# A change to a kernel

A Trainium2 kernel in raw Bass. Each change is traced through the code before it is run; then its result is given, and at the end why.

## The inputs

The reference program's inputs, by name, type and shape:

~~~text
x: float32 [16, 100, 128]
ctx_1024: float32 [16, 1444, 128]
mask_BxSxS2_ik0: int32 [16, 100, 1444]
mask_Bx1x1xS2_ik0: int32 [16, 1, 1, 1444]
L0_xattn_W: float32 [128, 128]
L0_xattn_b: float32 [128]
L0_ffn_routers: float32 [4, 128, 16]
L0_ffn_W1: float32 [16, 128, 512]
L0_ffn_W2: float32 [16, 512, 128]
L1_xattn_wq: float32 [128, 128]
L1_xattn_bq: float32 [128]
L1_xattn_wk: float32 [128, 128]
L1_xattn_bk: float32 [128]
L1_xattn_wv: float32 [128, 128]
L1_xattn_bv: float32 [128]
L1_xattn_wo: float32 [128, 128]
L1_xattn_bo: float32 [128]
L1_ffn_W_r: float32 [128, 128]
L1_ffn_W_k: float32 [128, 128]
L1_ffn_W_v: float32 [128, 128]
L1_ffn_mu_r: float32 [128]
L1_ffn_mu_k: float32 [128]
L2_xattn_wq: float32 [128, 128]
L2_xattn_bq: float32 [128]
L2_xattn_wk: float32 [128, 128]
L2_xattn_bk: float32 [128]
L2_xattn_wv: float32 [128, 128]
L2_xattn_bv: float32 [128]
L2_xattn_wo: float32 [128, 128]
L2_xattn_bo: float32 [128]
L2_ffn_router_w: float32 [128, 64]
L2_ffn_router_b: float32 [64]
L2_ffn_w1: float32 [64, 128, 32]
L2_ffn_b1: float32 [64, 32]
L2_ffn_w2: float32 [64, 32, 128]
L2_ffn_b2: float32 [64, 128]
L2_ffn_sw1: float32 [2, 128, 256]
L2_ffn_sb1: float32 [2, 256]
L2_ffn_sw2: float32 [2, 256, 128]
L2_ffn_sb2: float32 [2, 128]
L3_xattn_Wq: float32 [128, 128]
L3_xattn_bq: float32 [128]
L3_xattn_Wkv: float32 [128, 256]
L3_xattn_bkv: float32 [256]
L3_xattn_Wproj: float32 [128, 128]
L3_xattn_bproj: float32 [128]
L3_xattn_gq: float32 [8]
L3_xattn_gk: float32 [8]
L3_ffn_Wg: float32 [128, 8]
L3_ffn_W1: float32 [8, 128, 512]
L3_ffn_b1: float32 [8, 512]
L3_ffn_W2: float32 [8, 512, 128]
L3_ffn_b2: float32 [8, 128]
~~~

## The kernel

This version passes the check below. Parts that the changes do not touch are left out, as marked.

~~~python
from contextlib import ExitStack
import concourse.bass as bass
from concourse import mybir
F32 = mybir.dt.float32
F32R = mybir.dt.float32r
I32 = mybir.dt.int32
U32 = mybir.dt.uint32
ALU = mybir.AluOpType
ACT = mybir.ActivationFunctionType
X = mybir.AxisListType.X
B, SQ, D = 16, 100, 128
SK = 1444
NT = B * SQ
KT = (SK + 127) // 128
KLAST = SK - 128 * (KT - 1)
H, HD = 16, 8
GH = 4
GROUPS = H // GH
GQ = GH * SQ
TG = 4
BG = B // TG
NTG = NT // TG
# ... lines 23 to 40 left out
    def __init__(self, eng, sem, per=0):
        self.eng, self.sem, self.per, self.base, self.n = eng, sem, per, 0, 0
# ... lines 43 to 45 left out
    def done(self, ins):
        ins.then_inc(self.sem, 1)
        self.n += 1
        self.eng.wait_ge(self.sem, self.base + self.n)
class Scope:
# ... lines 51 to 61 left out
    def sb(self, name, shape, dtype=F32):
        return self.stack.enter_context(self.nc.sbuf_tensor(f"{self.tag}_{name}", shape, dtype))
# ... lines 64 to 68 left out
    def sems(self, names):
        return [self.sem(n) for n in names.split()]
# ... lines 71 to 75 left out
        block = c.block()
        @block.sync
        def _(sp):
            sp.dma_start(k.x[:, :, :], ins["x"].rearrange("b q d -> q b d")).then_inc(x_in, 16)
            sp.wait_ge(x_in, 16)
# ... lines 81 to 112 left out
        def _(dve):
            dve.wait_ge(made, 1)
            ch = Chain(dve, made)
            ch.n = 1
            ch.done(dve.tensor_reduce(k.groupmask[:, :], k.headmask[:, :].rearrange("p (g j) -> p j g", j=GH), X, ALU.add))
            ch.done(dve.tensor_reduce(k.first[:, :], k.inhead[:, :, :], X, ALU.add))
            ch.done(dve.tensor_scalar(k.negident[:, :], k.ident[0:H, 0:H], -1.0, None, ALU.mult))
def layernorm(nc, k, tag, rows_to=None, loads=None):
    with Scope(nc, tag) as c:
# ... lines 122 to 128 left out
        block = c.block()
        if loads is not None:
            @block.sync
            def _(sp):
                loads(sp)
        @block.vector
        def _(dve):
            ch = Chain(dve, step)
            for h, s in enumerate(halves):
                ch.done(dve.tensor_reduce(total[:, s], k.x[:, s, :], X, ALU.add))
                ch.done(dve.tensor_scalar(mean[:, s], total[:, s], 1.0 / D, None, ALU.mult))
                dve.tensor_tensor(centred[:, s, :], k.x[:, s, :],
                                  mean[:, s].unsqueeze(2).to_broadcast([SQ, B // 2, D]), ALU.subtract).then_inc(centred_ready, 1)
            for h, s in enumerate(halves):
                dve.wait_ge(squared, h + 1)
                ch.done(dve.tensor_reduce(spread[:, s], square[:, s, :], X, ALU.add))
                dve.tensor_scalar(var[:, s], spread[:, s], 1.0 / D, 1e-5, ALU.mult, ALU.add).then_inc(var_ready, 1)
            for h, s in enumerate(halves):
                dve.wait_ge(std_ready, h + 1)
                ch.done(dve.reciprocal(inv[:, s], std[:, s]))
                for g in range(h * TG // 2, (h + 1) * TG // 2):
                    s = slice(g * BG, (g + 1) * BG)
                    dve.tensor_tensor(square[:, s, :], centred[:, s, :],
                                      inv[:, s].unsqueeze(2).to_broadcast([SQ, BG, D]), ALU.mult).then_inc(xn_ready, 1)
        @block.tensor
        def _(pe):
            for g in range(TG):
                pe.wait_ge(xn_ready, g + 1)
                for j in range(BG):
                    last = pe.transpose(turned[:, g, j * SQ:(j + 1) * SQ], square[:, g * BG + j, :], k.ident[0:SQ, 0:SQ])
                last.then_inc(turned_ready, 1)
        @block.scalar
        def _(act):
            act.preload_act_table(ACT.Sqrt)
            for h, s in enumerate(halves):
                act.wait_ge(centred_ready, h + 1)
                act.activation(square[:, s, :], centred[:, s, :], ACT.Square).then_inc(squared, 1)
            for h, s in enumerate(halves):
                act.wait_ge(var_ready, h + 1)
                act.activation(std[:, s], var[:, s], ACT.Sqrt).then_inc(std_ready, 1)
            for g in range(TG):
                act.wait_ge(turned_ready, g + 1)
                act.copy(k.xnT[:, g * NTG:(g + 1) * NTG], turned[:, g, 0:NTG]).then_inc(copied, 1)
def l0_attention(nc, k, m, ins):
    with Scope(nc, "l0a") as c:
        w = c.sb("w", [128, D])
        bias = c.sb("b", [128, 1])
        (w_in,) = c.sems("w_in")
        def loads(sp):
            sp.dma_start(w[:, :], ins["L0_xattn_W"]).then_inc(w_in, 16)
            sp.dma_start(bias[:, :], ins["L0_xattn_b"]).then_inc(w_in, 16)
        layernorm(nc, k, "ln0", loads=loads)
        qT = c.sb("qT", [128, B, SQ])
# ... lines 182 to 187 left out
        probs = c.sb("probs", [SQ, 2, SK])
# ... lines 189 to 193 left out
        py = c.ps("py", [128, 2, 512])
        q_made, q_kept = c.sems("q_made q_kept")
        ctxT_in = c.sems("ctxT_in0 ctxT_in1")
        ctx_in = c.sems("ctx_in0 ctx_in1")
        mask_in = c.sems("mask_in0 mask_in1")
        m_made, pooled = c.sems("m_made pooled")
        q1_ready, scored, masked, maxed, exped, turned, kept, outed, added, step = c.sems(
            "q1_ready scored masked maxed exped turned kept outed added step")
        block = c.block()
        @block.sync
        def _(sp):
            def load(b, j, again):
                if again:
                    sp.wait_ge(scored, b - 1)
                sp.dma_start(ctxT[:, j, :], ins["ctxT"][b]).then_inc(ctxT_in[j], 16)
                if again:
                    sp.wait_ge(masked, b - 1)
# ... lines 211 to 216 left out
                sp.dma_start(ctxN[0:KLAST, j, KT - 1, :], ins["ctx_1024"][b][n:SK, :]).then_inc(ctx_in[j], 16)
# ... lines 218 to 223 left out
        def _(pool):
# ... lines 225 to 235 left out
            for at in range(0, BLOCKS * 128, SQ * B):
                n = min(SQ * B, BLOCKS * 128 - at) // B * B
                pool.dma_start(m.sorted[at:at + n, :].rearrange("(q b) d -> q b d", b=B),
                               m.rows[0:n // B, :, :]).then_inc(m.cleared, 16)
            with pool.Fori(0, E0) as e:
                pool.wait_ge(scored, e + 1)
# ... lines 242 to 246 left out
        def _(pe):
# ... lines 248 to 253 left out
            def scores(b, h, j):
# ... lines 255 to 260 left out
                last.then_inc(scored, 1)
            def outputs(b, h, j):
                pe.wait_ge(exped, b + 1)
# ... lines 264 to 284 left out
        def _(act):
            act.sem_inc(kept, 2)
            def exps(b, j):
# ... lines 288 to 290 left out
                act.activation(probs[:, j, :], logits[:, j, :], ACT.Exp, bias=negmax[:, j:j + 1],
                               accum_out=total[:, j:j + 1]).then_inc(exped, 1)
            def turns(b, j):
                act.wait_ge(turned, b + 3)
                act.wait_ge(outed, b + 1)
                act.copy(probsT[:, j, 0:KT - 1, :],
                         ps[:, j, 0:128 * (KT - 1)].rearrange("p (t q) -> p t q", q=128)[:, :, 0:SQ]).then_inc(step, 1)
                act.copy(probsT[0:KLAST, j, KT - 1, :],
                         ps[0:KLAST, j, 128 * (KT - 1):128 * (KT - 1) + SQ]).then_inc(step, 1)
# ... lines 300 to 313 left out
        def _(dve):
            dve.sem_inc(added, 2)
            for g in range(TG):
                dve.wait_ge(q_made, g + 1)
                dve.tensor_scalar(qT[:, g * BG:(g + 1) * BG, :], py[:, g % 2, 0:NTG].rearrange("p (b q) -> p b q", q=SQ), bias[:, 0:1],
# ... lines 319 to 322 left out
            def maxes(b, h, j):
                dve.tensor_copy(q1[:, j, :], qT[:, b, :]).then_inc(q1_ready, 1)
                dve.wait_ge(mask_in[j], 16 * h + 16)
                dve.tensor_scalar(dropped[:, j, :], mask[:, j, :], -1.0, 1.0, ALU.mult, ALU.add).then_inc(masked, 1)
                dve.wait_ge(masked, b + 1)
                dve.wait_ge(scored, b + 1)
                dve.scalar_tensor_tensor(logits[:, j, :], dropped[:, j, :], NEG, ps[0:SQ, j, 0:SK],
                                         ALU.mult, ALU.add).then_inc(base, 1)
                dve.wait_ge(base, b + 1)
                dve.tensor_reduce(negmax[:, j:j + 1], logits[:, j, :], X, ALU.max, negate=True).then_inc(maxed, 1)
            def adds(b, j):
                dve.wait_ge(exped, b + 1)
# ... lines 335 to 350 left out
PC = 2 * (HD + 1)
VC = GROUPS * PAIRS * PC
UNITS = KT * GROUPS
SPAN = 3
SLOTS = UNITS // SPAN
# ... lines 356 to 362 stand in the diff
        self.anyvalid = o.sb("anyvalid", [128, B])
def keys_values(nc, k, store, ins):
    with Scope(nc, "kv") as c:
        w = c.sb("w", [128, 3, 2, D])
        cols = c.sb("cols", [128, 4])
        eps = c.sb("eps", [128, 1])
        maskcol = c.sb("maskcol", [128, B, KT], I32)
# ... lines 370 to 376 stand in the diff
        klog = c.sb("klog", [128, 512])
        kinv = c.sb("kinv", [128, 3, 512])
        kp = c.ps("kp", [128, 3, 512])
        vp = c.ps("vp", [128, 3, 512])
        np_ = c.ps("np", [128, 2, 512])
        w_in, mask_in = c.sems("w_in mask_in")
# ... lines 383 to 390 stand in the diff
        @block.sync
        def _(sp):
            for n in (1, 2, 3):
                sp.dma_start(w[:, n - 1, 0, :], ins[f"wk{n}"]).then_inc(w_in, 16)
                sp.dma_start(w[:, n - 1, 1, :], ins[f"wv{n}"]).then_inc(w_in, 16)
                sp.dma_start(cols[:, n - 1:n], ins[f"bk{n}"]).then_inc(w_in, 16)
            sp.dma_start(cols[:, 3:4], ins["gk3"]).then_inc(w_in, 16)
            sp.dma_start(maskcol[:, :, :], ins["keymask_cols"]).then_inc(mask_in, 16)
# ... lines 399 to 407 stand in the diff
                    sp.wait_ge(v_full, 3 * i + 3)
                    sp.dma_start(ctxT[:, b % 2, 0:SK], ins["ctxT"][b + 2]).then_inc(ctx_in[b % 2], 16)
            for j in range(2):
                sp.wait_ge(k_out[j], 16 * len(ITEMS) // 2)
            for j in range(3):
                sp.wait_ge(v_out[j], 16 * B)
        @block.tensor
        def _(pe):
            pe.wait_ge(w_in, 160)
# ... lines 417 to 426 stand in the diff
                pe.wait_ge(sq_made, 3 * b + ci + 1)
                if 3 * b + ci >= 2:
                    pe.wait_ge(n_logged, 3 * b + ci - 1)
# ... lines 430 to 436 stand in the diff
                last.then_inc(v_full, 1)
            for i, (b, n) in enumerate(ITEMS):
                if n == 1:
                    pe.wait_ge(ctx_in[b % 2], 16 * (b // 2) + 16)
                if i == 0:
                    pe.wait_ge(counted, 3)
                for ci in range(3):
                    key(i, b, n, ci)
                for ci in range(3):
                    value(i, b, n, ci)
                    if n == 3:
                        norm(b, ci)
        @block.scalar
        def _(act):
            act.preload_act_table_set("natural_log_exp_and_others")
            act.wait_ge(w_in, 160)
            def high(i, n, ci):
                a, m = KCHUNKS[ci]
# ... lines 455 to 467 stand in the diff
            def inverse(b, ci):
                a, m = KCHUNKS[ci]
                q = 3 * b + ci
                act.wait_ge(n_full, q + 1)
                if q:
                    act.wait_ge(inv_made, q)
                act.activation(klog[:, 0:m], np_[:, q % 2, 0:m], ACT.Ln, bias=eps[:, 0:1]).then_inc(n_logged, 1)
                act.wait_ge(n_logged, q + 1)
                if b:
                    act.wait_ge(normal, q - 2)
                act.activation(kinv[:, ci, 0:m], klog[:, 0:m], ACT.Exp, scale=-0.5).then_inc(inv_made, 1)
            for i, (b, n) in enumerate(ITEMS):
                for ci in range(3):
                    if n < 3:
                        high(i, n, ci)
                    else:
                        raw(i, b, ci)
                for ci in range(3):
                    if n == 1:
                        act.wait_ge(v_full, 3 * i + ci + 1)
                        if ci == 0:
                            act.wait_ge(tails, 5)
# ... lines 490 to 496 stand in the diff
        def _(dve):
            ch = Chain(dve, step)
            dve.memset(ctxT[:, 0, SK:], 0.0).then_inc(tails, 1)
            dve.memset(ctxT[:, 1, SK:], 0.0).then_inc(tails, 1)
# ... lines 501 to 504 left out
            dve.sem_inc(ones_made, 2)
            dve.wait_ge(mask_in, 16)
            ch.done(dve.tensor_scalar(store.keep[:, :, :], maskcol[:, :, :], 0, None, ALU.not_equal))
            dve.tensor_reduce(anyrow[:, :], store.keep[:, :, :], X, ALU.max).then_inc(counted, 1)
            dve.wait_ge(counted, 2)
            ch.done(dve.tensor_scalar(store.anyvalid[:, :], np_[:, 0, 0:B], 1.0, None, ALU.min))
            ch.done(dve.tensor_scalar(none[:, :], store.anyvalid[:, :], -1.0, 1.0, ALU.mult, ALU.add))
            dve.tensor_tensor(store.keep[:, :, :], store.keep[:, :, :], none[:, :].unsqueeze(2).to_broadcast([128, B, KT]),
                              ALU.max).then_inc(counted, 1)
            dve.wait_ge(counted, 3)
            dve.wait_ge(w_in, 160)
            def heads(j, ci):
                return vst[:, j, 4 * ci:4 * ci + 4, :].rearrange("p t (h e) -> p (t h) e", e=HD + 1)[:, :, 0:HD]
            for i, (b, n) in enumerate(ITEMS):
# ... lines 519 to 529 stand in the diff
                            dve.wait_ge(v_out[n - 1], 16 * b)
                        from_ = vp[:, ci, :].rearrange("p (h e) -> p h e", e=HD)
                        if n == 2:
# ... lines 533 to 555 stand in the diff
    with Scope(nc, f"a{layer}") as c:
        wq = c.sb("wq", [128, D])
        wo = c.sb("wo", [128, D])
# ... lines 559 to 565 stand in the diff
        masks_in = c.sem("masks_in")
# ... lines 567 to 575 stand in the diff
            names = ["bq", "bv"] + (["gq"] if normed else [])
            for n, name in enumerate(names):
                sp.dma_start(cols[:, n:n + 1], ins[f"{name}{layer}"]).then_inc(cols_in, 16)
            sp.dma_start(wo[:, :], ins[f"wo{layer}"]).then_inc(w_in, 16)
            sp.dma_start(bo[:, :], ins[f"bo{layer}"].partition_broadcast(SQ)).then_inc(cols_in, 16)
            for b in range(2):
                load_keys(sp, b)
# ... lines 583 to 595 stand in the diff
        bound = c.sb("bound", [1, 2])
# ... lines 597 to 605 stand in the diff
            batchrow = c.sb("batchrow", [B, GQ])
# ... lines 607 to 636 stand in the diff
                at = 32 * g + (HD + 1) * j
                sp.dma_start(wo2[at:at + HD, p, :], ins[f"wo{layer}"][h * HD:(h + 1) * HD, :]).then_inc(wo_in, 16)
            for b in range(2, B):
# ... lines 640 to 648 stand in the diff
            for g in range(TG):
                pe.matmul(score[:, g * 512:g * 512 + NTG], wq[:, :], k.xnT[:, g * NTG:(g + 1) * NTG],
                          start=True, stop=True).then_inc(q_full, 1)
            if normed:
                for g in range(TG):
                    pe.wait_ge(q_ready, g + 1)
                    pe.matmul(score[:, g * 512:g * 512 + NTG], k.blockavg[:, :],
                              qsq[:, g * NTG:(g + 1) * NTG], start=True, stop=True).then_inc(q_full, 1)
# ... lines 657 to 659 left out
            for b in range(B):
                last = pe.matmul(numer[0:1, b * H:(b + 1) * H], prod[:, b:b + 1], k.headmask[:, :], start=True, stop=True)
            last.then_inc(bound_full, 1)
            def mix(b, t):
# ... lines 664 to 667 left out
                pe.wait_ge(exped, b * SLOTS + (4 * t + 3) // SPAN + 1)
                for p in range(PAIRS):
                    for g in range(GROUPS):
                        u = 4 * t + g
                        last = pe.matmul(numer[32 * g:32 * g + PC, p * 2 * SQ:(p + 1) * 2 * SQ],
                                         v[0:rows(t), j, t, (2 * g + p) * PC:(2 * g + p + 1) * PC],
                                         probs[0:rows(t), (b * SLOTS + u // SPAN) % NP,
                                               (u % SPAN) * GQ + p * 2 * SQ:(u % SPAN) * GQ + (p + 1) * 2 * SQ],
                                         start=(t == 0 and p == 0), stop=(t == KT - 1), skip_group_check=True)
                last.then_inc(mixed, 1)
            def maxima(b):
                j = b % 2
                if b:
                    pe.wait_ge(exped, b * SLOTS)
                    pe.wait_ge(added, b - 1)
                if masked:
                    pe.wait_ge(row_ready, b + 1)
                for h in range(H):
                    pe.wait_ge(max_free, b * H + h + 1)
# ... lines 687 to 694 stand in the diff
                    last.then_inc(max_full, 1)
                pe.wait_ge(max_free, b * H + H + 2)
                pe.transpose(misc[0:H, 0:SQ], rowmax[:, :], k.ident[0:SQ, 0:SQ]).then_inc(turned, 1)
                pe.wait_ge(shift_ready, b + 1)
            def scores(b, s, shifted):
                j, n = b % 2, b * SLOTS + s
                if n >= 2:
                    pe.wait_ge(exped, n - 1)
# ... lines 703 to 710 stand in the diff
                            last = pe.matmul(to, droprows[:, t * 128:(t + 1) * 128], batchrow[:, :], start=False, stop=True)
                last.then_inc(scored, 1)
# ... lines 713 to 720 stand in the diff
                        if b < B:
                            scores(b, s, shifted)
                        for t in range(KT):
                            at = (4 * t + 3) // SPAN + 2
                            if at == s and b < B:
                                mix(b, t)
                            if at == s + SLOTS and b:
# ... lines 728 to 738 left out
            pe.wait_ge(wo_in, 16 * H)
            pe.wait_ge(cleared, 2)
# ... lines 741 to 748 left out
        def _(act):
            act.wait_ge(cols_in, COLS)
            if normed:
                steps = Chain(act, a_step)
                act.preload_act_table_set("natural_log_exp_and_others")
                act.wait_ge(q_free, 1)
# ... lines 755 to 761 stand in the diff
            for n in range(B * SLOTS):
                b, s = divmod(n, SLOTS)
                act.wait_ge(scored, n + 1)
                if n >= NP:
                    pb, ps_ = divmod(n - NP, SLOTS)
                    act.wait_ge(mixed, pb * KT + (ps_ * SPAN + SPAN - 1) // GROUPS + 1)
                act.activation(probs[:, n % NP, :].rearrange("p (g q) -> p g q", g=SPAN), slot_ps[:, n % 2, :, 0:GQ],
                               ACT.Exp, scale=HSCALE).then_inc(exped, 1)
        @block.vector
        def _(dve):
            steps = Chain(dve, d_step)
            dve.memset(wo2[:, :, :], 0.0).then_inc(cleared, 1)
            if normed:
                dve.memset(eps[:, :], 1e-6).then_inc(q_free, 1)
            dve.wait_ge(cols_in, COLS)
            for g in range(TG):
                s = slice(g * BG, (g + 1) * BG)
                dve.wait_ge(q_full, g + 1)
                steps.done(dve.tensor_scalar(qT[:, s, :], score[:, g * 512:g * 512 + NTG].rearrange("p (b q) -> p b q", q=SQ),
                                             cols[:, 0:1], None, ALU.add))
                if masked:
                    steps.done(dve.tensor_tensor(qT[:, s, :], qT[:, s, :],
                                                 store.anyvalid[:, s].unsqueeze(2).to_broadcast([128, BG, SQ]), ALU.mult))
                if normed:
                    dve.tensor_tensor(qsq[:, g * NTG:(g + 1) * NTG].rearrange("p (b q) -> p b q", q=SQ), qT[:, s, :], qT[:, s, :],
                                      ALU.mult).then_inc(q_ready, 1)
            if normed:
                for g in range(TG):
# ... lines 790 to 804 stand in the diff
            if masked:
                dve.wait_ge(masks_in, 16)
                steps.done(dve.memset(droprows[:, :], 0.0))
                steps.done(dve.tensor_scalar(droprows[:, 0:SK], maskrow[:, :], 0, None, ALU.not_equal))
                steps.done(dve.tensor_reduce(any16[:, :], droprows[:, 0:SK], X, ALU.max))
                steps.done(dve.tensor_scalar(any16[:, :], any16[:, :], -NEG, None, ALU.mult))
                steps.done(dve.tensor_scalar(droprows[:, 0:SK], droprows[:, 0:SK], -1.0, any16[:, 0:1], ALU.add, ALU.mult))
            dve.wait_ge(bound_full, 1)
            steps.done(dve.tensor_reduce(bound[:, 0:1], numer[0:1, 0:B * H], X, ALU.max))
            steps.done(dve.tensor_scalar(bound[:, 1:2], bound[:, 0:1], SAFE / HSCALE, -1.0, ALU.is_lt, ALU.mult))
            dve.memset(numer[:, :], 0.0).then_inc(numer_free, 1)
# ... lines 816 to 830 stand in the diff
                if masked:
                    dve.tensor_copy(batchrow[:, :], k.ident[0:B, b:b + 1].to_broadcast([B, GQ])).then_inc(row_ready, 1)
                for h in range(H):
                    dve.wait_ge(max_full, b * H + h + 1)
                    dve.tensor_reduce(rowmax[:, h:h + 1], score[0:SQ, (h % 2) * 1536:(h % 2) * 1536 + SK], X, ALU.max)\
                        .then_inc(max_free, 1)
                dve.wait_ge(turned, b + 1)
                dve.tensor_tensor(shift[:, :, :], misc[0:H, 0:SQ].unsqueeze(1).to_broadcast([H, H, SQ]),
                                  k.negident[:, :].unsqueeze(2).to_broadcast([H, H, SQ]), ALU.mult).then_inc(shift_ready, 1)
            def batches(shifted):
# ... lines 841 to 843 left out
                if shifted:
                    dve.sem_inc(max_free, 2)
                for b in range(B + 1):
                    if shifted and b < B:
# ... lines 848 to 850 left out
                    if b:
                        dve.wait_ge(mixed, b * KT)
# ... lines 853 to 871 left out
def softmax_rows(dve, act_done, ch, logits, top, e, total, inv, probs, exp_ready, exped, E):
    wide = lambda a: a.unsqueeze(2).to_broadcast([SQ, B, E])
    ch.done(dve.tensor_reduce(top[:, :], logits[:, :, :], X, ALU.max))
    dve.tensor_tensor(e[:, :, :], logits[:, :, :], wide(top[:, :]), ALU.subtract).then_inc(exp_ready, 1)
    dve.wait_ge(exped, act_done)
# ... lines 877 to 888 left out
def l1_ffn(nc, k, ins):
    with Scope(nc, "f1") as c:
        w = c.sb("w", [128, 3, D])
        mu = c.sb("mu", [128, 4])
        (w_in,) = c.sems("w_in")
# ... lines 894 to 904 left out
        part = c.sb("part", [SQ, B, D])
        ps = c.ps("ps", [128, TG, 512])
        pv = c.ps("pv", [128, TG, 512])
        k_full, relued, squared, r_full, gated, v_full, step = c.sems(
            "k_full relued squared r_full gated v_full step")
        block = c.block()
        @block.vector
        def _(dve):
# ... lines 913 to 920 left out
            for g in range(TG):
                dve.wait_ge(relued, g + 1)
                dve.tensor_tensor(sq_k[:, g * NTG:(g + 1) * NTG], act_k[:, g * NTG:(g + 1) * NTG],
                                  act_k[:, g * NTG:(g + 1) * NTG], ALU.mult).then_inc(squared, 1)
            for g in range(TG):
                dve.wait_ge(v_full, g + 1)
# ... lines 927 to 932 left out
        def _(pe):
            pe.wait_ge(step, 3)
            for g in range(TG):
                pe.matmul(ps[:, g, 0:NTG], w[:, 1, :], xk[:, g * BG:(g + 1) * BG, :],
                          start=True, stop=True).then_inc(k_full, 1)
# ... lines 938 to 944 left out
            for g in range(TG):
# ... lines 946 to 950 left out
                last.then_inc(v_full, 1)
        @block.scalar
        def _(act):
            for g in range(TG):
                act.wait_ge(k_full, g + 1)
                act.activation(act_k[:, g * NTG:(g + 1) * NTG], ps[:, g, 0:NTG], ACT.Relu).then_inc(relued, 1)
            for g in range(TG):
                act.wait_ge(r_full, g + 1)
                act.activation(gate[:, g * BG:(g + 1) * BG, :], ps[0:SQ, g, :].rearrange("q (b d) -> q b d", d=D),
                               ACT.Sigmoid).then_inc(gated, 1)
def l2_ffn(nc, k, ins):
    with Scope(nc, "f2") as c:
# ... lines 963 to 971 left out
        (w_in,) = c.sems("w_in")
# ... lines 973 to 979 left out
        logits, e, probs, left, chosen = (c.sb(n, [SQ, B, E2]) for n in "logits e probs left chosen".split())
# ... lines 981 to 988 left out
        py = c.ps("py", [128, 2, 512])
        (routed, exp_ready, exped, top_done, weighted, turned, weightsT_ready, own_ready,
         h_full, h_free, w_full, h_ready, scaled, y_full, y_added, step, cut, picker_in) = c.sems(
            "routed exp_ready exped top_done weighted turned weightsT own_ready h_full h_free w_full "
            "h_ready scaled y_full y_added step cut picker_in")
        block = c.block()
        CH = HC2 + SC2
        @block.sync
        def _(sp):
            sp.wait_ge(cut, 3)
            for part in range(2):
                sp.dma_start(picker[part * E2:(part + 1) * E2, :, :].bitcast(F32), picked[:, :, :]).then_inc(picker_in, 16)
        @block.gpsimd
        def _(pool):
            band = picked[:, :, :].rearrange("e c (j f) -> e (c j) f", f=H2)
            pool.memset(picked[:, :, :], 1.0).then_inc(cut, 1)
            for n, sign in enumerate((-1, 1)):
                pool.wait_ge(cut, n + 1)
                pool.affine_select(out=band, in_=band, pattern=[[sign, E2], [0, H2]], base=0, channel_multiplier=-sign,
                                   compare_op=ALU.is_ge, fill=0.0).then_inc(cut, 1)
        @block.vector
        def _(dve):
# ... lines 1011 to 1016 left out
            for b in range(B):
                dve.max(best8[:, b, :], probs[:, b, :]).then_inc(top_done, 1)
# ... lines 1019 to 1030 left out
            dve.tensor_tensor(weights[:, :, 1, :].bitcast(F32R), left[:, :, :], weights[:, :, 0, :],
                              ALU.subtract).then_inc(weighted, 1)
# ... lines 1033 to 1070 left out
        def _(pe):
# ... lines 1072 to 1093 left out
            def group(g):
# ... lines 1095 to 1107 left out
                for j in range(BG):
                    to = py[0:SQ, 0, j * D:(j + 1) * D]
# ... lines 1110 to 1129 left out
def all_experts(nc, k, experts, E, func, gates, acc):
    with Scope(nc, "f3d") as c:
# ... lines 1132 to 1135 left out
        py = c.ps("py", [128, 2, 512])
        h_full, h_ready, y_full, y_added, own_ready, step = c.sems(
            "h_full h_ready y_full y_added own_ready step")
        block = c.block()
        HALVES = E // 2
        @block.sync
        def _(sp):
            with sp.Fori(1, HALVES) as i:
                for j in range(2):
                    sp.wait_ge(y_full, TG * (2 * i + j) - TG + 2)
                    experts.load(sp, 2 * i + j, j)
# ... lines 1147 to 1183 left out
        def _(act):
            act.sem_inc(h_ready, FC)
            act.preload_act_table(func)
            def ups(e, i, j):
                act.wait_ge(w_in[j], W_IN * i + W_IN)
                for g in range(TG):
                    s = TG * e + g
                    act.wait_ge(y_full, s + 1)
                    for ci in range(FC):
                        act.wait_ge(h_full, FC * s + ci + 1)
                        act.activation(hidden[:, g % 2, ci, :], ph[:, ci, 0:NTG], func,
                                       bias=b1[:, j, ci:ci + 1]).then_inc(h_ready, 1)
            act.sem_inc(y_full, 2)
            with act.Fori(0, HALVES) as i:
                ups(2 * i, i, 0)
                ups(2 * i + 1, i, 1)
        @block.vector
        def _(dve):
            dve.sem_inc(y_added, 2)
            def adds(e, j):
                dve.tensor_copy(own[:, j, :], gates[:, :, e]).then_inc(own_ready, 1)
                dve.wait_ge(own_ready, e + 1)
                for g in range(TG):
                    s = TG * e + g
                    dve.wait_ge(y_full, s + 3)
                    for jb in range(BG):
                        b = g * BG + jb
                        dve.scalar_tensor_tensor(acc[:, b, :], py[0:SQ, g % 2, jb * D:(jb + 1) * D], own[:, j, b:b + 1],
                                                 acc[:, b, :], ALU.mult, ALU.add).then_inc(step, 1)
                    dve.wait_ge(step, s * BG + BG)
                    dve.sem_inc(y_added, 1)
            with dve.Fori(0, HALVES) as i:
                adds(2 * i, 0)
                adds(2 * i + 1, 1)
def l0_round(nc, k, m, ins, layer):
    rows_, router = m.rows, m.router
    with Scope(nc, f"f0r{layer}") as c:
        logits, e, probs, hit, onehot, pos = (c.sb(n, [SQ, B, E0]) for n in "logits e probs hit onehot pos".split())
        before = c.sb("before", [SQ, B + 1, E0])
# ... lines 1223 to 1238 left out
        py = c.ps("py", [128, 2, 512])
# ... lines 1240 to 1246 left out
        block = c.block()
# ... lines 1248 to 1251 left out
        def groups(eng, group):
# ... lines 1253 to 1257 left out
        def _(sp):
            sp.wait_ge(sorted_, 16 * B)
            for i in range(BLOCKS // GB):
                sp.dma_start(xs[:, i * GB:(i + 1) * GB, :],
                             m.sorted[i * GB * 128:(i + 1) * GB * 128, :].rearrange("(s p) d -> p s d", p=128))\
                    .then_inc(xs_in[i], 16)
            for i in range(BLOCKS // GB):
                sp.wait_ge(ys_ready, C + (i + 1) * GB)
                sp.dma_start(m.outputs[i * GB * 128:(i + 1) * GB * 128, :].rearrange("(s p) d -> p s d", p=128),
                             ys[:, i * GB:(i + 1) * GB, :]).then_inc(ys_out, 16)
        @block.gpsimd
        def _(pool):
            pool.wait_ge(slot_ready, 1)
            if layer == 0:
                pool.wait_ge(m.cleared, 16 * -(-BLOCKS * 128 // NT))
            for b in range(B):
                pool.indirect_dma_start(m.sorted, bass.IndirectOffsetOnAxis(slot[:, b:b + 1], 0),
                                        rows_[:, b, :], None).then_inc(sorted_, 16)
            pool.wait_ge(sorted_, 16 * B)
            pool.wait_ge(ys_out, 16 * (BLOCKS // GB))
            for b in range(B):
                pool.indirect_dma_start(rows_[:, b, :], None, m.outputs,
                                        bass.IndirectOffsetOnAxis(slot[:, b:b + 1], 0)).then_inc(fetched[b // BG], 16)
# ... lines 1281 to 1337 left out
        def _(act):
            act.preload_act_table(ACT.Exp)
            act.wait_ge(exp_ready, 1)
            act.activation(e[:, :, :], e[:, :, :], ACT.Exp).then_inc(exped, 1)
            act.preload_act_table(ACT.Silu)
            act.sem_inc(silued, C)
            def group(i, head, tail):
                for n in range(GB):
                    s = i * GB + n
                    act.wait_ge(up_full, s + 2)
                    act.wait_ge(down_full, s + 1)
                    act.activation(hidden[:, n % 2, :, :], ph[:, n % 2, :].rearrange("p (c q) -> p c q", q=128),
                                   ACT.Silu).then_inc(silued, 1)
            groups(act, group)
            for g in range(TG if more else 0):
                act.wait_ge(rows_turned, g + 1)
                act.copy(k.xnT[:, g * NTG:(g + 1) * NTG], ph[:, g % 2, 0:NTG]).then_inc(copied, 1)
        @block.vector
        def _(dve):
# ... lines 1357 to 1394 left out
            def keep(s, j):
# ... lines 1396 to 1426 left out
    for layer in range(L0):
# ... lines 1428 to 1439 left out
        self.weights_in, self.router_in, self.cleared = o.sems("weights_in router_in cleared")
def l3_ffn(nc, k, ins):
    with Scope(nc, "f3") as o:
        gates = o.sb("gates", [SQ, B, E3])
        experts = Experts(o, ins)
        with Scope(nc, "f3r") as c:
# ... lines 1446 to 1454 left out
            logits, e, probs, hit, one1, one2, rest, pos, before, keep, left = (
# ... lines 1456 to 1463 left out
            routed, exp_ready, exped, ones_ready, counted, gated, turned, turned_in, b2_full, step = c.sems(
# ... lines 1465 to 1490 left out
            def _(act):
                act.preload_act_table(ACT.Exp)
                act.wait_ge(exp_ready, 1)
                act.activation(e[:, :, :], e[:, :, :], ACT.Exp).then_inc(exped, 1)
                act.wait_ge(turned, 1)
                act.copy(gatesT[:, :].rearrange("e (g t) -> e g t", g=TG), pt[0:E3, :, 0:NTG]).then_inc(turned_in, 1)
# ... lines 1497 to 1543 left out
        block = c.block()
        @block.sync
        def _(sp):
            sp.dma_start(out.rearrange("b q d -> q b d"), k.x[:, :, :]).then_inc(stored, 16)
            sp.wait_ge(stored, 16)
class Shared:
    pass
def program(nc, ins, out):
    k = Shared()
    with Scope(nc, "k") as c:
# ... lines 1554 to 1558 left out
        k.groupmask = c.sb("groupmask", [128, GH])
# ... lines 1560 to 1572 left out
        store = KeyStore(nc, c)
# ... lines 1574 to 1634 left out
~~~

## The check

Each version is built for the chip and then run in the instruction-level simulator with its race detector on. The run must end, and the outputs must be finite and agree with the reference within bounds. A version can fail by a data race, a semaphore race, a deadlock, NaN or inf, wrong values, a read of memory that it has not written, or a refusal by the build. The simulator fills memory that was never written with NaN and refuses most reads of bytes that still belong to an earlier tile.

## Change 1, to the kernel above

~~~diff
--- before.py
+++ after.py
@@ -356,7 +356,7 @@
 NP = 6
 class KeyStore:
     def __init__(self, nc, o):
-        self.keys = {n: nc.dram_tensor(f"keys{n}", (B, 2, 128, SK), F32, kind="Internal").ap() for n in (1, 2, 3)}
+        self.keys = {n: nc.dram_tensor(f"keys{n}", (B, 128, SK), F32, kind="Internal").ap() for n in (1, 2, 3)}
         self.values = {n: nc.dram_tensor(f"values{n}", (B, 128, KT * VC), F32, kind="Internal").ap() for n in (1, 2, 3)}
         self.peak = o.sb("peak", [128, 3, B])
         self.keep = o.sb("keep", [128, B, KT])
@@ -370,7 +370,7 @@
         anyrow = c.sb("anyrow", [128, B])
         none = c.sb("none", [128, B])
         ctxT = c.sb("ctxT", [128, 2, KT * 128])
-        split = c.sb("split", [128, 2, 2, SK])
+        keys = c.sb("keys", [128, 2, SK])
         vst = c.sb("vst", [128, 3, KT, VC])
         kraw = c.sb("kraw", [128, SK])
         ksq = c.sb("ksq", [128, 3, 512])
@@ -383,8 +383,9 @@
         ctx_in = c.sems("ctx_in0 ctx_in1")
         k_out = c.sems("k_out0 k_out1")
         v_out = c.sems("v_out0 v_out1 v_out2")
-        k_full, k_high, k_split, v_full, v_made, ones_made, sq_made, raw_made, n_full, n_logged, inv_made = c.sems(
-            "k_full k_high k_split v_full v_made ones_made sq_made raw_made n_full n_logged inv_made")
+        v_made = c.sems("v_made0 v_made1 v_made2")
+        k_full, k_made, v_full, ones_made, sq_made, raw_made, n_full, n_logged, inv_made = c.sems(
+            "k_full k_made v_full ones_made sq_made raw_made n_full n_logged inv_made")
         counted, step, tails, normal, logged = c.sems("counted step tails normal logged")
         block = c.block()
         ITEMS = [(b, n) for b in range(B) for n in (1, 2, 3)]
@@ -399,9 +400,12 @@
             for b in range(2):
                 sp.dma_start(ctxT[:, b, 0:SK], ins["ctxT"][b]).then_inc(ctx_in[b], 16)
             for i, (b, n) in enumerate(ITEMS):
-                sp.wait_ge(k_split, 3 * i + 3)
-                sp.dma_start(store.keys[n][b].rearrange("h p s -> p h s"), split[:, i % 2, :, :]).then_inc(k_out[i % 2], 16)
-                sp.wait_ge(v_made, 3 * i + 3)
+                if n < 3:
+                    sp.wait_ge(k_made, 6 * b + 3 * n)
+                else:
+                    sp.wait_ge(normal, 3 * b + 3)
+                sp.dma_start(store.keys[n][b], keys[:, i % 2, :]).then_inc(k_out[i % 2], 16)
+                sp.wait_ge(v_made[n - 1], 3 * b + 3)
                 sp.wait_ge(ones_made, b + 3)
                 sp.dma_start(store.values[n][b], vst[:, n - 1, :, :].rearrange("p t c -> p (t c)")).then_inc(v_out[n - 1], 16)
                 if n == 3 and b + 2 < B:
@@ -417,10 +421,20 @@
             pe.wait_ge(tails, 2)
             pe.wait_ge(counted, 1)
             pe.matmul(np_[:, 0, 0:B], k.ones[:, :], anyrow[:, :], start=True, stop=True).then_inc(counted, 1)
+            def key_read(b, n, ci):
+                if n == 1:
+                    pe.wait_ge(sq_made, 3 * b - 2 + ci)
+                else:
+                    pe.wait_ge(k_made, 6 * b + 3 * (n - 2) + ci + 1)
+            def value_read(b, n, ci):
+                if n == 1:
+                    pe.wait_ge(v_made[2], 3 * b - 2 + ci)
+                else:
+                    pe.wait_ge(v_made[n - 2], 3 * b + ci + 1)
             def key(i, b, n, ci):
                 a, m = KCHUNKS[ci]
                 if i:
-                    pe.wait_ge(k_split, 3 * i - 2 + ci)
+                    key_read(b, n, ci)
                 pe.matmul(kp[:, ci, 0:m], w[:, n - 1, 0, :], ctxT[:, b % 2, a:a + m], start=True, stop=True).then_inc(k_full, 1)
             def norm(b, ci):
                 a, m = KCHUNKS[ci]
@@ -430,7 +444,7 @@
                 pe.matmul(np_[:, (3 * b + ci) % 2, 0:m], k.blockavg[:, :], ksq[:, ci, 0:m], start=True, stop=True).then_inc(n_full, 1)
             def value(i, b, n, ci):
                 if i:
-                    pe.wait_ge(v_made, 3 * i - 2 + ci)
+                    value_read(b, n, ci)
                 for t in range(4 * ci, 4 * ci + 4):
                     last = pe.matmul(vp[:, ci, (t % 4) * D:(t % 4 + 1) * D], ctxT[:, b % 2, t * 128:(t + 1) * 128],
                                      w[:, n - 1, 1, :], start=True, stop=True)
@@ -455,13 +469,12 @@
                 act.wait_ge(k_full, 3 * i + ci + 1)
                 if ci == 0 and i >= 2:
                     act.wait_ge(k_out[i % 2], 16 * (i // 2))
-                act.activation(split[:, i % 2, 0, a:a + m].bitcast(F32R), kp[:, ci, 0:m], ACT.Identity,
-                               bias=cols[:, n - 1:n]).then_inc(k_high, 1)
+                act.activation(keys[:, i % 2, a:a + m], kp[:, ci, 0:m], ACT.Identity, bias=cols[:, n - 1:n]).then_inc(k_made, 1)
             def raw(i, b, ci):
                 a, m = KCHUNKS[ci]
                 act.wait_ge(k_full, 3 * i + ci + 1)
                 if b:
-                    act.wait_ge(k_split, 3 * i - 6)
+                    act.wait_ge(normal, 3 * b - 2 + ci)
                     act.wait_ge(n_full, 3 * b - 2 + ci)
                 act.activation(kraw[:, a:a + m], kp[:, ci, 0:m], ACT.Identity, bias=cols[:, 2:3]).then_inc(raw_made, 1)
                 act.activation(ksq[:, ci, 0:m], kp[:, ci, 0:m], ACT.Square, bias=cols[:, 2:3]).then_inc(sq_made, 1)
@@ -490,7 +503,7 @@
                             if b:
                                 act.wait_ge(v_out[0], 16 * b)
                         act.copy(vst[:, 0, 4 * ci:4 * ci + 4, :].rearrange("p t (h e) -> p (t h) e", e=HD + 1)[:, :, 0:HD],
-                                 vp[:, ci, :].rearrange("p (h e) -> p h e", e=HD)).then_inc(v_made, 1)
+                                 vp[:, ci, :].rearrange("p (h e) -> p h e", e=HD)).then_inc(v_made[0], 1)
                     if n == 3:
                         inverse(b, ci)
         @block.vector
@@ -519,11 +532,6 @@
                 j = i % 2
                 for ci in range(3):
                     a, m = KCHUNKS[ci]
-                    high, low = split[:, j, 0, a:a + m], split[:, j, 1, a:a + m]
-                    if n < 3:
-                        dve.wait_ge(k_high, 3 * (i - b) + ci + 1)
-                        dve.scalar_tensor_tensor(low.bitcast(F32R), kp[:, ci, 0:m], cols[:, n - 1:n], high,
-                                                 ALU.add, ALU.subtract).then_inc(k_split, 1)
                     if n > 1:
                         dve.wait_ge(v_full, 3 * i + ci + 1)
                         if ci == 0 and b:
@@ -533,23 +541,24 @@
                             keep = store.keep[:, b, 4 * ci:4 * ci + 4]
                             dve.tensor_tensor(vst[:, 1, 4 * ci:4 * ci + 4, :].rearrange("p t (h e) -> p t h e", e=HD + 1)[:, :, :, 0:HD],
                                               vp[:, ci, :].rearrange("p (t h e) -> p t h e", t=4, e=HD),
-                                              keep.unsqueeze(2).unsqueeze(3).to_broadcast([128, 4, H, HD]), ALU.mult).then_inc(v_made, 1)
+                                              keep.unsqueeze(2).unsqueeze(3).to_broadcast([128, 4, H, HD]), ALU.mult).then_inc(v_made[1], 1)
                         else:
-                            dve.tensor_copy(heads(2, ci), from_).then_inc(v_made, 1)
+                            dve.tensor_copy(heads(2, ci), from_).then_inc(v_made[2], 1)
                     if n == 3:
                         q = 3 * b + ci
                         dve.wait_ge(inv_made, q + 1)
-                        dve.scalar_tensor_tensor(kraw[:, a:a + m], kraw[:, a:a + m], cols[:, 3:4], kinv[:, ci, 0:m],
-                                                 ALU.mult, ALU.mult).then_inc(normal, 1)
-                        dve.wait_ge(normal, q + 1)
                         if ci == 0 and i >= 2:
                             dve.wait_ge(k_out[j], 16 * (i // 2))
-                        ch.done(dve.tensor_copy(high.bitcast(F32R), kraw[:, a:a + m]))
-                        dve.tensor_tensor(low.bitcast(F32R), kraw[:, a:a + m], high, ALU.subtract).then_inc(k_split, 1)
+                        dve.scalar_tensor_tensor(keys[:, j, a:a + m], kraw[:, a:a + m], cols[:, 3:4], kinv[:, ci, 0:m],
+                                                 ALU.mult, ALU.mult).then_inc(normal, 1)
                 if n == 2:
                     dve.tensor_copy(vst[:, 1, :, :].rearrange("p t (h e) -> p t h e", e=HD + 1)[:, :, :, HD],
                                     store.keep[:, b, :].unsqueeze(2).to_broadcast([128, KT, H])).then_inc(ones_made, 1)
-                dve.tensor_reduce(store.peak[:, n - 1, b:b + 1], split[:, j, 0, :], X, ALU.max,
+                if n < 3:
+                    dve.wait_ge(k_made, 6 * b + 3 * n)
+                else:
+                    dve.wait_ge(normal, 3 * b + 3)
+                dve.tensor_reduce(store.peak[:, n - 1, b:b + 1], keys[:, j, :], X, ALU.max,
                                   apply_absolute_value=True).then_inc(logged, 1)
 def heads_attention(nc, k, ins, layer, store):
     masked, normed = layer == 2, layer == 3
@@ -559,7 +568,7 @@
         wo2 = c.sb("wo2", [128, PAIRS, D])
         cols = c.sb("cols", [128, 4])
         bo = c.sb("bo", [SQ, D])
-        kstack = c.sb("kstack", [128, 2, GROUPS * SK + 128 - KLAST], F32R)
+        kT = c.sb("kT", [128, 2, KT * 128])
         v = c.sb("v", [128, 2, KT, VC])
         w_in, wo_in, cols_in, cleared = c.sems("w_in wo_in cols_in cleared")
         k_in, v_in = c.sems("k_in0 k_in1"), c.sems("v_in0 v_in1")
@@ -567,9 +576,7 @@
         maskrow = c.sb("maskrow", [B, SK], I32) if masked else None
         def load_keys(sp, b):
             j = b % 2
-            for part in range(4):
-                sp.dma_start(kstack[32 * part:32 * part + 32, j, 0:GROUPS * SK].rearrange("p (g s) -> p g s", g=GROUPS).bitcast(F32),
-                             store.keys[layer][b][part % 2].rearrange("(g p) s -> p g s", g=GROUPS)).then_inc(k_in[j], 16)
+            sp.dma_start(kT[:, j, 0:SK], store.keys[layer][b]).then_inc(k_in[j], 16)
             sp.dma_start(v[:, j, :, :].rearrange("p t c -> p (t c)"), store.values[layer][b]).then_inc(v_in[j], 16)
         def loads(sp):
             sp.dma_start(wq[:, :], ins[f"wq{layer}"]).then_inc(w_in, 16)
@@ -583,13 +590,12 @@
             if masked:
                 sp.dma_start(maskrow[:, :], ins["keymask"].rearrange("b o s -> (b o) s")).then_inc(masks_in, 16)
         layernorm(nc, k, f"ln{layer}", loads=loads)
-        qrep = c.sb("qrep", [128, GROUPS, B, SQ])
+        qT = c.sb("qT", [128, B, SQ])
         qmax = c.sb("qmax", [128, B])
         prod = c.sb("prod", [128, B])
         bvrep = c.sb("bvrep", [128, SQ])
-        qstack = c.sb("qstack", [128, 2, H, SQ], F32R)
+        qblock = c.sb("qblock", [128, 2, GH, SQ])
         probs = c.sb("probs", [128, NP, SPAN * GQ])
-        qparts = c.sb("qparts", [128, 2, NT])
         own = c.sb("own", [128, PAIRS, SQ])
         rden = c.sb("rden", [128, PAIRS, SQ])
         att = c.sb("att", [128, PAIRS, SQ])
@@ -597,9 +603,6 @@
         unsafe = c.sb("unsafe", [1, 1], I32)
         rowmax = c.sb("rowmax", [SQ, H])
         shift = k.xnT[0:H, :].rearrange("h (a q) -> h a q", q=SQ)
-        early = probs[:, :, :].rearrange("p n c -> p (n c)")
-        qT = early[:, 0:NT].rearrange("p (b q) -> p b q", q=SQ)
-        qsq = early[:, NT:2 * NT]
         if masked:
             droprows = c.sb("droprows", [B, KT * 128])
             any16 = c.sb("any16", [B, 1])
@@ -607,30 +610,23 @@
         if normed:
             eps = c.sb("eps", [128, 1])
             qlog = c.sb("qlog", [128, 512])
+            qinv = c.sb("qinv", [128, NT])
+            qsq = probs[:, :, :].rearrange("p n c -> p (n c)")[:, 0:NT]
         score = c.ps("score", [128, 2 * SPAN * 512])
         numer = c.ps("numer", [128, 512])
         misc = c.ps("misc", [128, 512])
         slot_ps = score[:, :].rearrange("p (s g c) -> p s g c", s=2, g=SPAN)
-        q_full, q_free, q_ready, q_split = c.sems("q_full q_free q_ready q_split")
-        rep_in = c.sems("rep_in0 rep_in1")
+        q_full, q_free, q_ready = c.sems("q_full q_free q_ready")
         bias_full, prod_ready, bound_full, flag_ready, parted = c.sems("bias_full prod_ready bound_full flag_ready parted")
-        scored, exped, mixed, qstack_ready = c.sems("scored exped mixed qstack_ready")
+        scored, exped, mixed, qblock_ready = c.sems("scored exped mixed qblock_ready")
         numer_free, own_ready, den_full, att_ready, y_full, added = c.sems(
             "numer_free own_ready den_full att_ready y_full added")
         max_full, max_free, turned, shift_ready, row_ready = c.sems("max_full max_free turned shift_ready row_ready")
         d_step, f_step, a_step, m_step = c.sems("d_step f_step a_step m_step")
         block = c.block()
         COLS = 16 * (3 + (1 if normed else 0))
-        def replicate(eng, groups, done):
-            for part, n in enumerate((0, 0, 1, 1)):
-                if part in (0, 2):
-                    eng.wait_ge(q_split, n + 1)
-                for g in groups:
-                    eng.dma_start(qrep[32 * part:32 * part + 32, g, :, :].rearrange("p b q -> p (b q)"),
-                                  qparts[32 * g:32 * g + 32, n, :]).then_inc(done, 16)
         @block.sync
         def _(sp):
-            replicate(sp, range(2, GROUPS), rep_in[1])
             sp.wait_ge(cleared, 1)
             for h in range(H):
                 g, p, j = h // GH, h % GH // 2, h % 2
@@ -640,9 +636,6 @@
                 sp.wait_ge(scored, (b - 1) * SLOTS)
                 sp.wait_ge(mixed, (b - 1) * KT)
                 load_keys(sp, b)
-        @block.gpsimd
-        def _(pool):
-            replicate(pool, range(0, 2), rep_in[0])
         @block.tensor
         def _(pe):
             pe.wait_ge(w_in, 32)
@@ -687,8 +680,8 @@
                     g = h // GH
                     for a, m in KCHUNKS:
                         at = (h % 2) * 1536 + a
-                        last = pe.matmul(score[0:SQ, at:at + m], qstack[:, j, h, :],
-                                         kstack[:, j, g * SK + a:g * SK + a + m], start=True, stop=not masked)
+                        last = pe.matmul(score[0:SQ, at:at + m], qblock[32 * g:32 * g + 32, j, h % GH, :],
+                                         kT[32 * g:32 * g + 32, j, a:a + m], start=True, stop=not masked)
                         if masked:
                             last = pe.matmul(score[0:SQ, at:at + m], batchrow[:, 0:SQ], droprows[:, a:a + m],
                                              start=False, stop=True)
@@ -703,8 +696,8 @@
                 for i in range(SPAN):
                     t, g = divmod(s * SPAN + i, GROUPS)
                     to = slot_ps[:, n % 2, i, 0:GQ]
-                    last = pe.matmul(to, kstack[:, j, g * SK + t * 128:g * SK + (t + 1) * 128],
-                                     qstack[:, j, g * GH:(g + 1) * GH, :], start=True, stop=not shifted)
+                    last = pe.matmul(to, kT[32 * g:32 * g + 32, j, t * 128:(t + 1) * 128],
+                                     qblock[32 * g:32 * g + 32, j, :, :], start=True, stop=not shifted)
                     if shifted:
                         last = pe.matmul(to, k.ones[0:H, :], shift[:, g * GH:(g + 1) * GH, :], start=False, stop=not masked)
                         if masked:
@@ -713,8 +706,8 @@
             def batches(shifted):
                 for b in range(B + 1):
                     if b < B:
-                        pe.wait_ge(k_in[b % 2], 64 * (b // 2) + 64)
-                        pe.wait_ge(qstack_ready, b + 1)
+                        pe.wait_ge(k_in[b % 2], 16 * (b // 2) + 16)
+                        pe.wait_ge(qblock_ready, b + 1)
                         if shifted:
                             maxima(b)
                     for s in range(SLOTS):
@@ -755,7 +748,7 @@
                 for g in range(TG):
                     act.wait_ge(q_full, TG + g + 1)
                     steps.done(act.activation(qlog[:, 0:NTG], score[:, g * 512:g * 512 + NTG], ACT.Ln, bias=eps[:, 0:1]))
-                    act.activation(qparts[:, 0, g * NTG:(g + 1) * NTG], qlog[:, 0:NTG], ACT.Exp, scale=-0.5).then_inc(q_free, 1)
+                    act.activation(qinv[:, g * NTG:(g + 1) * NTG], qlog[:, 0:NTG], ACT.Exp, scale=-0.5).then_inc(q_free, 1)
                     act.wait_ge(q_free, g + 2)
             else:
                 act.preload_act_table(ACT.Exp)
@@ -790,15 +783,12 @@
                     s = slice(g * BG, (g + 1) * BG)
                     dve.wait_ge(q_free, g + 2)
                     steps.done(dve.scalar_tensor_tensor(qT[:, s, :], qT[:, s, :], cols[:, 2:3],
-                                                        qparts[:, 0, g * NTG:(g + 1) * NTG].rearrange("p (b q) -> p b q", q=SQ),
+                                                        qinv[:, g * NTG:(g + 1) * NTG].rearrange("p (b q) -> p b q", q=SQ),
                                                         ALU.mult, ALU.mult))
-            dve.tensor_copy(qparts[:, 0, :].bitcast(F32R), early[:, 0:NT]).then_inc(q_split, 1)
-            dve.wait_ge(q_split, 1)
-            dve.tensor_tensor(qparts[:, 1, :].bitcast(F32R), early[:, 0:NT], qparts[:, 0, :], ALU.subtract).then_inc(q_split, 1)
             dve.tensor_copy(bvrep[:, :], cols[:, 1:2].to_broadcast([128, SQ])).then_inc(prod_ready, 1)
             steps.done(dve.tensor_reduce(qmax[:, :], qT[:, :, :], X, ALU.max, apply_absolute_value=True))
             dve.tensor_tensor(prod[:, :], qmax[:, :], store.peak[:, layer - 1, :], ALU.mult).then_inc(prod_ready, 1)
-            dve.memset(kstack[:, :, GROUPS * SK:].bitcast(F32), 0.0).then_inc(cleared, 1)
+            dve.memset(kT[:, :, SK:], 0.0).then_inc(cleared, 1)
             dve.wait_ge(bias_full, 1)
             steps.done(dve.tensor_tensor(bo[:, :], bo[:, :], misc[0:SQ, 0:D], ALU.add))
             steps.done(dve.tensor_tensor(k.x[:, :, :], k.x[:, :, :], bo[:, :].unsqueeze(1).to_broadcast([SQ, B, D]), ALU.add))
@@ -816,15 +806,11 @@
             dve.tensor_scalar(unsafe[:, :], bound[:, 1:2], 1.0, None, ALU.add).then_inc(flag_ready, 1)
             def block_queries(b):
                 j = b % 2
-                if b == 0:
-                    for n in range(2):
-                        dve.wait_ge(rep_in[n], 128)
                 if b >= 2:
                     dve.wait_ge(scored, (b - 1) * SLOTS)
-                dve.tensor_tensor(qstack[:, j, :, :].rearrange("p (g j) q -> p g j q", j=GH),
-                                  qrep[:, :, b, :].unsqueeze(2).to_broadcast([128, GROUPS, GH, SQ]),
-                                  k.groupmask[:, :].unsqueeze(1).unsqueeze(3).to_broadcast([128, GROUPS, GH, SQ]),
-                                  ALU.mult).then_inc(qstack_ready, 1)
+                dve.tensor_tensor(qblock[:, j, :, :], qT[:, b, :].unsqueeze(1).to_broadcast([128, GH, SQ]),
+                                  k.groupmask[:, :].unsqueeze(2).to_broadcast([128, GH, SQ]),
+                                  ALU.mult).then_inc(qblock_ready, 1)
             def maxima(b):
                 if b:
                     dve.wait_ge(scored, b * SLOTS)
~~~

### Trace

1. Hunks in order, without judgement.
   - `KeyStore.keys`: DRAM loses the high/low axis.
   - kv buffers: `split` becomes `keys` [128, 2, SK].
   - kv semaphores: `k_high`/`k_split` become `k_made`; `v_made` becomes three.
   - kv sync: the store waits on `k_made` or `normal`, then `v_made[n - 1]`.
   - kv PE: `key_read`/`value_read` guard `kp`/`vp`.
   - kv ACT: `high` writes `keys`; `raw` waits on `normal`; `v_made[0]`.
   - kv DVE: no low half; n = 3 writes `keys` directly; the peak reduce waits on `k_made`/`normal`.
   - attention: `kstack`/`qstack`/`qrep`/`qparts` become `kT`/`qblock`/`qT`/`qinv`; `k_in` rises 16 per load; `replicate`, `rep_in` and `q_split` go.
   - attention PE: K=32 matmuls on partitions 32g to 32g+31.

2. Space. `kstack` took 2·(4·1444+92)·4 = 46944 bytes; `kT` takes 12288. `qrep` 25600 becomes `qT` 6400, `qstack` 12800 becomes `qblock` 3200, `qparts` 12800 goes and `qinv` 6400 comes. In kv, `split` halves. Everything shrinks; no room problem.

3. Counts of `k_made`. ACT increments it for n = 1, 2 only, six per batch. The store of (b, n) waits for `6 * b + 3 * n`: (0,1) needs 3, (0,2) needs 6, (15,2) needs 96, and the total is 96. `normal` reaches 3b+3 after batch b. These are exact.

4. Is `kp` overwritten before it is read? For (1,1), ci=0, `key_read` waits `sq_made` ≥ 1: the Square of (0,3) chunk 0, which follows the kraw read on the FIFO ACT queue. For (0,2), `k_made` ≥ ci+1; for (0,3), ≥ 4+ci. At b=15, n=1, `sq_made` ≥ 43+ci, which is batch 14's chunk. DVE no longer reads `kp`, so the bank has one reader engine. Closed by `pe.wait_ge(sq_made, 3 * b - 2 + ci)` and its sibling.

5. `vp`: (1,1) waits `v_made[2]` ≥ 1+ci, (0,2) waits `v_made[0]` ≥ 1+ci, (0,3) waits `v_made[1]` ≥ 1+ci. Each names exactly the previous item's copy of that chunk, and each semaphore now has one incrementing engine. `kraw` reuse: `raw` at b=1 waits `normal` ≥ 1+ci, the DVE read of that chunk. `ksq` waits `n_full` likewise. `kinv` waits `normal` ≥ q-2. All close.

6. `keys[:, i % 2, :]` has two readers: the store DMA, and the DVE reduce `dve.tensor_reduce(store.peak[:, n - 1, b:b + 1], keys[:, j, :], ...)`, which increments `logged`. The next writer two items later is ACT for n = 1, 2 and DVE for n = 3. Does the ACT writer wait for the reduce? Its waits in `high` are `k_full` ≥ 3i+ci+1 and `k_out[i % 2]` ≥ 16·(i//2). No printed ACT, PE or sync line waits on `logged`.
   In the old code PE's `pe.wait_ge(k_split, 3 * i - 2 + ci)` needed a DVE result of item i-1, issued after the peak of item i-2. Through `k_full` that ordered the peak before ACT's write. That wait has gone.

7. Trace i=3, (1,1), buffer 1; the earlier user is item 1, (0,2). ACT needs `k_out[1]` ≥ 16. That store was issued after sync saw `k_made` ≥ 6; sync's earlier wait is `v_made[0]` ≥ 3 (and `ones_made` ≥ 3, which can count the first n=2 ones copy after the initial `sem_inc` of 2, itself before the peak of item 1). None needs the peak of item 1.
   ACT also needs `k_full` ≥ 10. PE key(3) waits `sq_made` ≥ 1 and `ctx_in[1]` ≥ 16. Earlier on PE, the values of item 2 wait `v_made[1]` ≥ 1, 2, 3. On DVE, those three increments precede the ones copy and then the peak, so they do not cover it. `norm` waits on ACT's `sq_made` and `n_logged`.

8. ACT's own history before high(3): `raw` with b=0 has no `normal` wait; `inverse(0, ci)` waits `n_full`, `inv_made` and `n_logged`, with no `normal` wait because b=0. The value copy of item 0 waits `v_full` and `tails`. So no chain from the item 1 peak reaches ACT's write of `keys[:, 1, 0:m]`. DVE reads and ACT writes the same bytes unordered. FIFO on each engine orders nothing between the two, which the Trainium skill's overview states: engines are parallel and synchronize only through semaphores.

9. Is this confined to one place? Item 4, (1,2), buffer 0, follows item 2, (0,3). PE reached key(4) after value(3), which needed `v_made[2]` ≥ 3. DVE increments that third count before the last `normal`. ACT's `k_out[0]` ≥ 32 adds `normal` ≥ 3, but the peak of item 2 comes after that `normal`. Again uncovered. For later b, `raw` and `inverse` wait only on batch b-1's `normal`, and the ctxT reload reflects batch b-2's work, so the gap recurs. Item 2 overwriting item 0 is safe: both peak and writer are on DVE, and between them DVE waits for `v_full`, which PE raises after waiting for item 1's `v_made[1]`, raised after the peak.

10. Attention: `groupmask[p, j]` is 1 where head(p) % 4 == j, so partitions 32g to 32g+31 of `qblock` hold head 4g+j in block j, matching `kT` rows. `k_in` gets 16 per load and PE waits 16·(b//2)+16: 16 at b=0, 128 at b=14. Reload of buffer j follows `scored` ≥ (b-1)·SLOTS. The pad 1444 to 1535 is zeroed by DVE before any `qblock_ready`. `qsq` in `probs` is consumed (`q_full` ≥ 8) before ACT's first Exp.

11. Row tiles: in `scores` the three matmuls of a slot use three banks, and slot n+2 waits for the Exp of n. The shifted branch follows a row-tile-g matmul by one on `k.ones[0:H, :]`, row tile 0, in the same bank. The PSUM page of the Trainium skill warns that TensorE writes from different row tiles into one bank can collide. This arises only when the bound flag sends the kernel down the shifted path, so it stays a lesser possibility.

12. Ranking: the unordered pair of step 7 lies in `keys_values`, ahead of attention on these keys, and the missing order holds on every schedule. Step 11 is conditional and later. No count, shape or space fault was found. The forecast is a data race on `keys`, between the DVE peak reduce of item 1 and ACT's write for item 3.

Verdict before the run: it fails with a data race (chance of passing: 6 in 100).

### Result

The version failed with a data race.

~~~text
RaceCondition: Single-core race (core 0)
WRITE(kv_keys) without proper synchronization with prior op READ(kv_keys) which is DVE instruction #591, but this WRITE is only synchronized with DVE instructions through #590.
Prior Instruction I-8568 : DVE TensorReduce wait:S[kv_k_made]>=6 out=[dt.float32@k_peak_set+16:[[48, 128], [1, 1]]] in=[dt.float32@kv_keys_set+1444:[[2888, 128], [1, 1444]]] op=AluOpType.max axis=AxisListType.X apply_absolute_value=True  update:S[kv_logged]++1
Current Instruction I-7714 : ACT Activation wait:S[kv_k_out1]>=16 out=[dt.float32@kv_keys_set+1444:[[2888, 128], [1, 512]]] in=[dt.float32@kv_kp_set:[[1536, 128], [1, 512]], dt.float32@kv_cols_set:[[4, 128], [1, 1]], 1, 0] func=ActivationFunctionType.Identity  update:S[kv_k_made]++1
~~~

## Trying a fix

Steps 6 to 9 found this. READ #591 is item 1's peak (`kv_k_made` >= 6); the ACT write is item 3's `high`, waiting `kv_k_out1` >= 16 and covered only through DVE #590. `high` must also wait for `logged` >= i - 1, covering both buffers.

~~~diff
--- before.py
+++ after.py
@@ -470,4 +470,5 @@
                 if ci == 0 and i >= 2:
                     act.wait_ge(k_out[i % 2], 16 * (i // 2))
+                    act.wait_ge(logged, i - 1)
                 act.activation(keys[:, i % 2, a:a + m], kp[:, ci, 0:m], ACT.Identity, bias=cols[:, n - 1:n]).then_inc(k_made, 1)
             def raw(i, b, ci):
~~~

DVE raises `logged` once per item, so i - 1 means the peaks of items 0 to i - 2 are done: 2 for item 3, 3 for item 4. Those peaks need only `k_made` or `normal` from earlier items, so no cycle forms. Writers with n = 3 follow the peak on DVE itself, behind DVE's wait for `v_full`, which PE raises after waiting for a `v_made[1]` raised after that peak. The left risks are a printed-out-of-sight use of `logged` and the attention's row tiles in the shifted branch, which this race may have hidden. Chance of passing: 85 in 100.

The patched version passed the check.

The run confirms that the ACT wait on `logged` closes the race in the simulator; the patched version was not run on a chip. It cures the fault and gives up only ACT's overlap with the peak two items back. "Those peaks need only `k_made` or `normal`" is false: DVE's queue first passes waits such as `v_full`, `v_out` and `inv_made`. No cycle formed.

## Why change 1 failed

Before the change, PE's wait on `k_split` took in a DVE result issued after the older peak, and `k_full` carried that order to ACT. The deciding rule is in the overview of the Trainium skill: engines are parallel and synchronize only through semaphores. A chip has the same missing order, so `peak`, and the bound computed from it, could come from mixed keys.

The trace in hindsight. Steps 6 to 8 decided it, and step 9 rightly extended it to item 2 with item 4, which the same ACT wait covers. Step 9's "Item 2 overwriting item 0 is safe: both peak and writer are on DVE" does not rest on same-engine order alone. The patched version adds no wait there and passes: DVE's wait for `v_full`, behind item 1's `v_made[1]` raised after the peak, already orders the pair. Step 11's row-tile doubt on the shifted path is untouched by the repair, and the simulator pass does not settle it for a chip.

To carry over. When a change drops one engine's stage and its semaphore from the producer of a reused buffer, list every remaining reader of the buffer, reductions for statistics included, and check that the next writer is ordered after each one, not only after the store DMA.
